# A change to a kernel

A Trainium2 kernel in raw Bass for eight cores. Each change is traced through the code before it is run; then its result is given, and at the end why.

## The inputs

From the reference program:

~~~python
kernel_name = 'mk_seq_postln_d2_jaxref_1024_09e852'
~~~

The reference program's inputs, by name, type and shape, before any split over the cores:

~~~text
L0_attn_x: float32 [8, 2048, 1024]
L0_attn_wq: float32 [1024, 256]
L0_attn_bq: float32 [256]
L0_attn_wqc: float32 [256, 896]
L0_attn_bqc: float32 [896]
L0_attn_wqr: float32 [1024, 128]
L0_attn_bqr: float32 [128]
L0_attn_wkv: float32 [1024, 256]
L0_attn_bkv: float32 [256]
L0_attn_wkr: float32 [1024, 128]
L0_attn_bkr: float32 [128]
L0_attn_wkc: float32 [256, 896]
L0_attn_bkc: float32 [896]
L0_attn_wv: float32 [256, 1024]
L0_attn_bv: float32 [1024]
L0_attn_wo: float32 [1024, 1024]
L0_attn_bo: float32 [1024]
L0_ffn_Wg: float32 [1024, 32]
L0_ffn_W1: float32 [32, 1024, 512]
L0_ffn_W2: float32 [32, 512, 1024]
L0_ffn_W3: float32 [32, 1024, 512]
L0_ffn_Ws1: float32 [1024, 1024]
L0_ffn_Ws2: float32 [1024, 1024]
L0_ffn_Ws3: float32 [1024, 1024]
L1_attn_wq: float32 [64, 1024]
L1_attn_wk: float32 [64, 1024]
L1_attn_wv: float32 [64, 1024]
L1_attn_wo: float32 [1024, 64]
L1_ffn_w_gate: int32 [3072, 1024]
L1_ffn_w_up: int32 [3072, 1024]
L1_ffn_w_down: int32 [1024, 3072]
~~~

## The kernel

This version passes the check below. Parts that the changes do not touch are left out, as marked.

~~~python
import math
import numpy as np
import ml_dtypes
import concourse.bass as bass
import concourse.mybir as mybir
from concourse.bass import IndirectOffsetOnAxis
from concourse.bass_utils import run_bass_kernel_spmd
F32 = mybir.dt.float32
BF16 = mybir.dt.bfloat16
I32 = mybir.dt.int32
U32 = mybir.dt.uint32
U8 = mybir.dt.uint8
AF = mybir.ActivationFunctionType
ALU = mybir.AluOpType
AX = mybir.AxisListType
# ... lines 16 to 26 left out
FIRST = [0]
for _c, _dd in UNITS:
    FIRST.append(FIRST[-1] + 4 * (_c + 1))
NSTEP = FIRST[-1]
STEP = []
for _u, (_c, _dd) in enumerate(UNITS):
    for _kb in range(4 * (_c + 1)):
        STEP.append((_u, _c, _dd, _kb))
MASKED = [0]
for _u, _c, _dd, _kb in STEP:
    MASKED.append(MASKED[-1] + (_kb >= 4 * _c))
NE = 5
PAIR_LAST = {FIRST[8 * _c + 8] // 2 - 1: _c for _c in range(NCH)}
SUMMED = [0]
for _p in range(NSTEP // 2):
    SUMMED.append(SUMMED[-1] + (_p not in PAIR_LAST))
SH0, SH1, FF0, NPASS = 0, 33, 34, 40
# ... lines 44 to 49 left out
SWI = [(SH0, c) for c in range(NCH)] + [(1 + e, None) for e in range(EXP)] \
# ... lines 51 to 55 left out
def source(p):
    if p in (SH0, SH1):
# ... lines 58 to 61 left out
def loads(p):
    if source(p)[0] in ("sh", "direct"):
        return [("wd", p, i) for i in range(6)]
    return [("wl", p)]
# ... lines 66 to 73 left out
def outproj_items(tt):
    out = []
    for hf in range(2):
        out += [([("op", tt, hf, i)], i == 3) for i in range(4)]
        out[-1][0].append(("oe", tt, hf))
    return out
def router_items(tt):
    return [([("tp", tt, 0, 0)], False), ([("tp", tt, 0, 1), ("te", tt, 0)], True),
            ([("tp", tt, 1, 0)], False), ([("tp", tt, 1, 1), ("te", tt, 1)], True),
            ([("rt", tt, 0), ("xt", tt)], False), ([("rt", tt, 1), ("rl", tt)], True),
            ([("rm", tt), ("re", tt)], True)]
def norm_one(c):
    ta, tb, tc, td = [4 * c + i for i in range(4)]
    op = {tt: outproj_items(tt) for tt in (ta, tb, tc, td)}
    rt = {tt: router_items(tt) for tt in (ta, tb, tc, td)}
    for i in range(3):
        op[tc][i][0].append(("L1", ta, i))
        rt[ta][2 * i][0].append(("L1", tc, i))
    op[tc][5][0].append(("L2", ta))
    op[tc][6][0].append(("L3", ta))
    op[td][2][0].append(("L2", tb))
    op[td][4][0].append(("L3", tb))
# ... lines 96 to 108 stand in the diff
    def put(g, *items):
        fixed.setdefault(g, []).extend(items)
    put(12, *[("N", 3, 0, h) for h in range(2)], ("NQ", 3))
    put(14, *[("N", 3, 1, h) for h in range(2)])
    put(15, ("NM", 3))
    put(3, ("B", 2))
    put(18, ("lwo",))
# ... lines 116 to 126 stand in the diff
    for c in range(NCH):
        e = FIRST[8 * c + 8]
        put(e + 2, ("SE", c), ("EV", 8 * c + 7))
        if c < 3:
            for i in range(4):
                put(e + 3 + i, ("RQ", c, i))
            put(e + 7, ("HL", c))
    queue, held, spread, credit = [], False, [], 0.0
    for g in range(NSTEP + 3):
        if g < NSTEP:
            seq.append(("S", g))
        if g >= 3:
            seq.append(("X", g - 3))
            if g % 2 == 0:
# ... lines 141 to 147 stand in the diff
            it = spread.pop(0)
            seq += [it, ("NO",) + it[1:]]
            if not spread:
                queue += norm_one(it[1])
        elif queue and (credit >= 1.0 or spread):
            items, closed = queue.pop(0)
            credit -= 1.0
            seq += items
            held = not closed
    for items, closed in queue:
        seq += items
def tail_steps(seq):
    def flat(slots):
        return [it for items, closed in slots for it in items]
    def gu(c, m):
        return [("gu", SH0, c, m)]
    def up(c, m):
        return [("up", SH0, c, m)]
    def dn(c, m):
        return [("dn", SH0, c, 2 * m), ("dn", SH0, c, 2 * m + 1)]
    def rows(tt):
        return [("tp", tt, 0, 0), ("tp", tt, 0, 1), ("te", tt, 0), ("tp", tt, 1, 0), ("tp", tt, 1, 1), ("te", tt, 1),
                ("xt", tt)]
    def logits(tt):
        return [("rt", tt, 0), ("rt", tt, 1), ("rl", tt)]
    def fold(tt):
        return [("rm", tt), ("re", tt)]
# ... lines 175 to 202 stand in the diff
def expert_steps(seq):
    late = loads(AFTER[0])
    for e in range(EXP):
        for m in range(4):
            seq.append(("eg", e, m))
            if e and m < 3:
                seq += [("ed", e - 1, 2 * m), ("ed", e - 1, 2 * m + 1), ("sc", 3 * (e - 1) + m)]
            if e + 1 < EXP and m < 3:
                b = 3 * (e + 1) + m
                seq.append(("tr", b))
                if b + NXG < NBLK:
                    seq.append(("gt", b + NXG))
            if e and m == 2:
                late += loads(AFTER[e]) if e in AFTER and AFTER[e] < FF0 else []
                if e == 27:
                    seq += [("lx2", c) for c in range(3)]
            take = 1 + m % 2
            seq += late[:take]
            late = late[take:]
    return late
def combine_steps(seq, late):
    for c in range(NCH):
        for m in range(4):
            seq.append(("gu", SH1, c, m))
# ... lines 227 to 231 left out
            else:
# ... lines 233 to 235 left out
                if (c, m) == (1, 1):
                    seq += late + loads(AFTER[31])
                if (c, m) == (2, 0):
                    seq += loads(AFTER[32])
    for tt in range(12, 16):
        combine_tile(seq, tt)
    seq += loads(AFTER[SH1])
    seq += [("Q", 0), ("M2b", 15), ("t2", 14), ("kv", 13), ("kv", 14), ("t2", 15), ("Q", 1), ("My", 15),
            ("kv", 15), ("en",), ("Q", 2), ("LM", 0), ("LM", 1), ("Q", 3)]
def combine_tile(seq, tt):
    for hf in range(2):
        seq.append(("dc", tt, hf))
        n = 2 * tt + hf + NYR
        if n < 32:
            seq.append(("yl", n))
    seq.append(("M2a", tt))
    if tt >= 1:
        seq.append(("M2b", tt - 1))
    if tt >= 2:
        seq.append(("t2", tt - 2))
    if tt >= 3:
        seq.append(("kv", tt - 3))
def last_steps(seq):
# ... lines 259 to 267 left out
    for i, (p, c) in enumerate(FFN_UNITS):
        for m in range(4):
            seq.append(("gu", p, c, m))
            tt = 4 * c + 4 + m
            if p == FF0 and c < 3:
                if m >= 2:
                    seq.append(("t3", tt - 2))
                seq += out(tt)
                if m:
                    seq.append(("N2b", tt - 1))
            if p == FF0 + 1 and c < 3:
                seq += [[("N2b", 4 * c + 7), ("t3", 4 * c + 6)], [("t3", 4 * c + 7)], [], []][m]
            if i:
                q, b = FFN_UNITS[i - 1]
                seq += [("dn", q, b, 2 * m), ("dn", q, b, 2 * m + 1)]
                if q == NPASS - 1:
                    seq.append(("Za", 4 * b + m))
                    if 4 * b + m:
                        seq.append(("Zb", 4 * b + m - 1))
                if m == 3 and b == 3 and q in AFTER:
                    seq += loads(AFTER[q])
    for t in range(4):
        seq += [("dn", NPASS - 1, 3, 2 * t), ("dn", NPASS - 1, 3, 2 * t + 1), ("Za", 12 + t), ("Zb", 11 + t)]
    seq.append(("Zb", 15))
def build_sequence():
    seq = []
    for c in range(NCH):
        seq += [("A", c, m) for m in (4, 5)] + [("RP", c, nm) for nm in "qk"] \
            + [("A", c, m) for m in range(4)] + [("G7", c)] + ([("B", c - 2)] if c >= 2 else [])
        if c + 2 < NCH:
            seq.append(("lx", c + 2))
        if c == 1:
            seq += [("cast", 0), ("cast", 1)]
        for j in range(8):
            seq.append(("V", c, j))
            if c and j % 2:
                seq.append(("N", c - 1, j // 4, j // 2 % 2))
        if c:
            seq += [("NQ", c - 1), ("NM", c - 1)]
        for i in range(14):
            seq.append(("C", c, i))
# ... lines 309 to 316 left out
class SelfSem:
# ... lines 318 to 321 left out
    def mark(self, instr):
        self.n += 1
        return instr.then_inc(self.handle, 1)
    def wait(self):
        self.eng.wait_ge(self.handle, self.n)
class Kern:
    def __init__(self):
# ... lines 329 to 351 left out
        din("diagsel", [128, 8]); din("ones", [128, 128])
# ... lines 353 to 374 left out
        self.diagsel = sb("diagsel_s", [128, 8], F32)
# ... lines 376 to 380 left out
        self.nr = sb("nr", [128, 8], F32)
        self.diag = sb("diag", [128, 8], F32)
        self.mhalf = sb("mhalf", [128, 1], F32)
# ... lines 384 to 402 left out
    def memory(self):
# ... lines 404 to 426 left out
        self.hot = [f(190464 + 1024 * i, 256).rearrange("p (s n) -> p s n", s=2) for i in range(2)]
# ... lines 428 to 467 left out
    def bank(self, slot, n=1):
        b = BANK[slot]
        return self.psum[:, b * 512:(b + n) * 512]
# ... lines 471 to 475 left out
    def use(self, key):
        slot, n = self.filled[key]
        return self["full_" + slot], n, self["free_" + slot], slot
    def stats(self, tt):
        return self.st[:, (tt % 4) * 24:(tt % 4) * 24 + 24]
def pass_end(p):
    if SH0 < p < SH1:
        return ("ed", p - 1, 5)
    return ("dc", 15, 1) if p == SH1 else ("dn", p, 3, 7)
# ... lines 485 to 490 left out
def wait_pass(K, eng, p):
    if BEFORE[p] is not None:
        full, n, free, slot = K.use(pass_end(BEFORE[p]))
# ... lines 494 to 498 left out
        full, n, free, slot = K.use(("op", 15, 1))
        eng.wait_ge(full, n)
    elif p == 3:
        eng.wait_ge(K["score"], NSTEP)
        full, n, free, slot = K.use(("gu", SH0, 2, 3))
# ... lines 504 to 509 left out
    slot = "b%d" % ((28 * c + order) % 6)
    n, free, full = K.take(slot, ("A", c, m))
# ... lines 512 to 523 left out
        full, n, evacuated, slot = K.use(("A", c, 1))
        t.wait_ge(evacuated, n)
    slot = "b%d" % ((28 * c + 6 + j) % 6)
    n, free, full = K.take(slot, ("V", c, j))
# ... lines 528 to 540 left out
        full, n, evacuated, slot = K.use(("A", c, 3))
        t.wait_ge(evacuated, n)
    slot = "b%d" % ((28 * c + 14 + i) % 6)
    n, free, full = K.take(slot, ("C", c, i))
# ... lines 545 to 551 left out
def pe_norms(K, t, c, w, h):
    slot = "f7" if c == 3 else fslot(w)
    if h == 0:
        n, free, full = K.take(slot, ("N", c, w))
# ... lines 556 to 565 left out
def pe_bound(K, t, c):
    n, free, full = K.take("f7", ("B", c))
    t.wait_ge(free, n)
    t.wait_ge(K["diag"], c + 1)
    t.matmul(K.bank("f7")[:, 0:8], K.ones, K.diag, start=True, stop=True).then_inc(full, 1)
def pe_score(K, t, g):
    u, c, dd, kb = STEP[g]
# ... lines 573 to 587 left out
    u, c, dd, kb = STEP[g]
# ... lines 589 to 602 left out
    u, c, dd, kb = STEP[2 * pair]
    if dd == 0 and kb == 0:
        n, free, full = K.take("f6", ("SM", c))
# ... lines 606 to 615 left out
def pe_broadcast(K, t, c, dd):
    slot = "f7" if c < 3 else fslot(dd)
    n, free, full = K.take(slot, ("BC", c, dd))
# ... lines 619 to 625 left out
def pe_outproj(K, t, tt, hf, i):
# ... lines 627 to 629 left out
    if r == 0 and hf == 0 and i == 0:
        for dd in (6, 7):
            full, n, normed, slot = K.use(("BC", c, dd))
            t.wait_ge(normed, n)
    slot = filler(tt, hf)
    if i == 0:
        n, free, full = K.take(slot, ("op", tt, hf))
# ... lines 637 to 646 left out
    slot = filler(tt, hf)
    if i == 0:
        n, free, full = K.take(slot, ("tp", tt, hf))
# ... lines 650 to 659 left out
    slot = filler(tt, tt)
    if i == 0:
        n, free, full = K.take(slot, ("rt", tt))
# ... lines 663 to 672 left out
def pe_table(K, t, j):
    c, i = j // 8, j % 8
    slot = filler(4 * c, 1)
    if i == 0:
        n, free, full = K.take(slot, ("tb", c))
        t.wait_ge(free, n)
    t.wait_ge(K["hot"], j + 1)
    for q in range(2):
        mm = t.matmul(K.bank(slot)[:, 0:192], K.hot[j % 2][:, q, :], K.val[j % 2][:, q, :, :],
# ... lines 682 to 684 left out
    slot = filler(tt, tt + 1)
    n, free, full = K.take(slot, ("rm", tt))
# ... lines 687 to 690 left out
def pe_prefix(K, t, c):
    slot = filler(4 * c, 0)
    n, free, full = K.take(slot, ("pf", c))
# ... lines 694 to 704 left out
    full, n, free, slot = K.use(("A", c, m))
# ... lines 706 to 712 left out
    full, n, free, slot = K.use(("C", c, i))
# ... lines 714 to 716 left out
    a.activation(dst, K.bank(slot), AF.Gelu, bias=b[:, m:m + 1]).then_inc(free, 1)
# ... lines 718 to 721 left out
def act_exp(K, a, g):
    u, c, dd, kb = STEP[g]
    a.wait_ge(K["score"], g + 1)
    if dd == 0 and kb == 0:
        full, n, copied, slot = K.use(("B", c))
# ... lines 727 to 736 left out
    a.activation(K.E[g % NE][:, :, 128 * j:512], ps[:, :, 128 * j:512], AF.Exp,
                 bias=K.negmb[:, c * 8 + dd:c * 8 + dd + 1], scale=0.125).then_inc(K["exp"], 1)
def act_route(K, a, c):
    a.wait_ge(K["rsub"], c + 1)
    a.activation(K.sub, K.sub, AF.Exp)
    a.activation(K.t4, K.t4, AF.Exp).then_inc(K["rexp"], 1)
def rsqrt_guess(K, v, own, x, half, r):
    bits = r.bitcast(I32)
    v.tensor_scalar(half, x, -0.5, None, ALU.mult)
    own.mark(v.tensor_scalar(bits, x.bitcast(I32), 1, None, ALU.arith_shift_right))
    own.wait()
    own.mark(v.tensor_scalar(bits, bits, -1.0, RSQRT_MAGIC, ALU.mult, ALU.add))
def rsqrt_steps(K, v, own, n, half, r, a):
    own.wait()
    for _ in range(n):
        own.mark(v.tensor_tensor(a, r, r, ALU.mult))
        own.wait()
        own.mark(v.tensor_tensor(a, a, half, ALU.mult))
# ... lines 755 to 763 stand in the diff
    if c == 0 and nm == "q":
        v.wait_ge(K["bias"], 16 * 4)
    if nm == "q":
        v.wait_ge(K["cs%d" % (c % 2)], 32 * (c // 2 + 1))
    v.wait_ge(full, n)
    if c:
        v.wait_ge(K["g7"], 2 * c)
    ps, sin, r, x = K.bank(slot), K.sin[c % 2], K.rot[nm], K.rope[nm]
    v.scalar_tensor_tensor(r[0:64, :], ps[64:128, :], K.bA[64:128, m:m + 1], sin[64:128, :], ALU.add, ALU.mult)
    v.scalar_tensor_tensor(r[64:128, :], ps[0:64, :], K.bA[0:64, m:m + 1], sin[0:64, :], ALU.add, ALU.mult)
    v.scalar_tensor_tensor(x, ps, K.bA[:, m:m + 1], K.cos[c % 2], ALU.add, ALU.mult).then_inc(free, 1)
    v.wait_ge(free, n)
    v.tensor_tensor(x, x, r, ALU.add).then_inc(K["roped"], 1)
def dve_value(K, v, c, j):
    tt, hf = 4 * c + j // 2, j % 2
    full, n, free, slot = K.use(("V", c, j))
    v.wait_ge(full, n)
    v.tensor_tensor(K.v[:, tt, 4 * hf:4 * hf + 4, :], K.bank(slot).rearrange("p (d n) -> p d n", d=4),
                    K.bv_b[:, hf * 512:(hf + 1) * 512].rearrange("p (d n) -> p d n", d=4),
                    ALU.add).then_inc(free, 1)
def dve_square(K, v, c, dd):
    if dd < 7:
        full, n, free, slot = K.use(("C", c, dd))
        v.wait_ge(free, n)
    else:
        v.wait_ge(K["g7"], 2 * c + 2)
    if c and dd == 0:
        full, n, free, slot = K.use(("N", c - 1, 1))
# ... lines 792 to 824 stand in the diff
    v.tensor_copy(K.negmb[:, c * 8:(c + 1) * 8], K.bank(slot)[:, 0:8]).then_inc(free, 1)
def dve_mask(K, v, g):
    u, c, dd, kb = STEP[g]
    j = kb - 4 * c
    e = K.E[g % NE][:, :, 128 * j:128 * j + 128]
    v.wait_ge(K["exp"], g + 1)
    v.tensor_tensor(e, e, K.tri.rearrange("p (i n) -> p i n", i=1).broadcast_to([128, 2, 128]),
                    ALU.mult).then_inc(K["msk"], 1)
def dve_evac(K, v, u):
    c, dd = UNITS[u]
    v.wait_ge(K["ctx"], FIRST[u + 1])
    if u >= 8:
        full, n, normed, slot = K.use(("BC", c - 1, dd))
        v.wait_ge(normed, n)
    v.tensor_copy(K.cx[:, dd, :], K.bank("d%d" % (4 + u % 2))).then_inc(K["cxe"], 1)
def dve_sums(K, v, c):
    full, n, free, slot = K.use(("SM", c))
    v.wait_ge(full, n)
# ... lines 843 to 850 left out
    v.tensor_tensor(rec[:, a:512], ps[0:64, a:512], rec[:, a:512], ALU.add).then_inc(free, 1)
def dve_recip(K, v, c, i):
    full, n, free, slot = K.use(("SM", c))
# ... lines 854 to 856 left out
def dve_split(K, v, own, c):
    v.wait_ge(K["rcp"], 4 * c + 4)
    if c:
        full, n, free, slot = K.use(("BC", c - 1, 7))
        v.wait_ge(full, n)
    own.mark(v.tensor_copy(K.hl[0:64, :], K.rec[:, :]))
    own.wait()
    v.tensor_tensor(K.hl[64:128, :], K.rec[:, :], K.hl[0:64, :], ALU.subtract).then_inc(K["hl"], 1)
def dve_norm(K, v, c, dd):
    full, n, free, slot = K.use(("BC", c, dd))
    v.wait_ge(full, n)
    v.wait_ge(K["cxe"], 8 * c + dd + 1)
    v.tensor_tensor(K.q[:, c, dd, :], K.cx[:, dd, :], K.bank(slot), ALU.mult).then_inc(free, 1)
def dve_bias(K, v, own):
    own.mark(v.memset(K.bo2, 0.0))
    own.wait()
    v.wait_ge(K["bo"], 16)
    own.mark(v.tensor_copy(K.bo2[0:1, :], K.bo_f))
    own.wait()
    v.tensor_tensor(K.bo2[32:33, :], K.bo_f, K.bo2[0:1, :], ALU.subtract).then_inc(K["bo2"], 1)
def dve_outproj(K, v, tt, hf):
    full, n, free, slot = K.use(("op", tt, hf))
# ... lines 879 to 882 left out
    v.tensor_tensor(y, y, K.bank(slot), ALU.add).then_inc(free, 1)
    v.wait_ge(free, n)
    v.bn_stats(K.stats(tt)[:, 6 * hf:6 * hf + 6], y).then_inc(K["st"], 1)
def dve_norm1_stats(K, v, own, tt, part):
    s = K.st[:, (tt % 4) * 24:(tt % 4) * 24 + 48].rearrange("p (t w) -> p t w", t=2)
    x, half, a, r = (s[:, :, i:i + 1] for i in (14, 15, 16, 17))
    own.wait()
    if part == 0:
# ... lines 891 to 893 left out
        own.mark(op)
        own.wait()
        own.mark(v.tensor_scalar(x, s[:, :, 13:14], LNEPS, None, ALU.add))
        own.wait()
        rsqrt_guess(K, v, own, x, half, r)
    if part == 1:
        rsqrt_steps(K, v, own, 2, half, r, a)
    if part == 2:
        rsqrt_steps(K, v, own, 1, half, r, a)
        own.mark(v.scalar_tensor_tensor(s[:, :, 18:19], s[:, :, 12:13], -1.0, r, ALU.mult, ALU.mult))
def dve_norm1_row(K, v, own, tt):
    s = K.stats(tt)
    own.wait()
    if tt >= 2:
        v.wait_ge(K["xn%d" % (tt % 2)], 16 * (tt // 2))
    v.tensor_scalar(K.xb[tt % 2], K.y[:, tt, :], s[:, 17:18], s[:, 18:19], ALU.mult, ALU.add).then_inc(K["xb1"], 1)
def dve_norm1_y(K, v, own, tt):
# ... lines 911 to 913 left out
    else:
        own.wait()
    y = K.y[:, tt, :]
    v.tensor_scalar(y, y, s[:, 17:18], s[:, 18:19], ALU.mult, ALU.add).then_inc(K["yn1"], 1)
def dve_transpose32(K, v, tt, hf):
    full, n, free, slot = K.use(("tp", tt, hf))
# ... lines 920 to 931 left out
        full, n, free, slot = K.use(("tp", tt, hf))
# ... lines 933 to 936 left out
def act_norm1_row(K, a, tt):
    if tt == 12:
        full, n, copied, slot = K.use(("tb", 2))
# ... lines 940 to 944 left out
    full, n, free, slot = K.use(("tp", tt, 1))
# ... lines 946 to 952 left out
        full, n, free, slot = K.use(("tp", tt, hf))
# ... lines 954 to 956 left out
    full, n, free, slot = K.use(("rt", tt))
# ... lines 958 to 962 left out
def dve_slots(K, v, own, c):
    full, n, free, slot = K.use(("pf", c))
    v.wait_ge(full, n)
    pr = K.bank(slot)[:, 0:128].rearrange("p (t o e) -> p t o e", t=4, o=1)
    v.tensor_tensor(K.tmp.rearrange("p (t r e) -> p t r e", t=4, r=4),
                    K.oh.rearrange("p (t r e) -> p t r e", t=4, r=4),
                    pr.broadcast_to([128, 4, 4, 32]), ALU.mult).then_inc(free, 1)
    v.wait_ge(free, n)
    own.mark(v.reduce_sum(K.pos.rearrange("p (s o) -> p s o", o=1),
                          K.tmp.rearrange("p (s e) -> p s e", s=16), axis=AX.X))
    if c < 3:
        own.mark(v.reduce_sum(K.mtot.rearrange("p (e o) -> p e o", o=1),
                              K.M.rearrange("p (t e) -> p e t", t=4), axis=AX.X))
    v.wait_ge(K["rexp"], c + 1)
    own.mark(v.reduce_sum(K.se.rearrange("p (t o) -> p t o", o=1),
                          K.sub.rearrange("p (t e) -> p t e", t=4), axis=AX.X))
    own.wait()
    if c < 3:
        own.mark(v.tensor_tensor(K.mrun, K.mrun, K.mtot, ALU.add))
    own.mark(v.tensor_scalar(K.jj, K.pos, 128.0, None, ALU.is_ge))
    own.mark(v.reciprocal(K.se, K.se))
    own.wait()
    own.mark(v.scalar_tensor_tensor(K.jj, K.pos, 256.0, K.jj, ALU.is_ge, ALU.add))
    v.tensor_tensor(K.wt.rearrange("p (t r) -> p t r", t=4), K.t4.rearrange("p (t r) -> p t r", t=4),
                    K.se.rearrange("p (t o) -> p t o", o=1).broadcast_to([128, 4, 4]), ALU.mult)
    own.wait()
    v.scalar_tensor_tensor(K.blk, K.ixf, 3.0, K.jj, ALU.mult, ALU.add)
    v.scalar_tensor_tensor(K.lane, K.jj, -128.0, K.pos, ALU.mult, ALU.add).then_inc(K["slot"], 1)
def dve_place(K, v, j):
# ... lines 992 to 999 left out
    v.tensor_tensor(K.hot[j % 2], lane.broadcast_to([128, 2, 128]), one.broadcast_to([128, 2, 128]),
                    ALU.is_equal)
    for q in range(2):
        s = 2 * i + q
        v.tensor_scalar(K.val[j % 2][:, q, 0, :], K.iota[:, 0:NBLK], K.blk[:, s:s + 1],
                        K.number[:, 16 * c + s:16 * c + s + 1], ALU.is_equal, ALU.mult)
        op = v.tensor_scalar(K.val[j % 2][:, q, 1, :], K.iota[:, 0:NBLK], K.blk[:, s:s + 1],
                             K.wt[:, s:s + 1], ALU.is_equal, ALU.mult)
    op.then_inc(K["hot"], 1)
def dve_table(K, v, own, c):
    full, n, free, slot = K.use(("tb", c))
# ... lines 1011 to 1015 left out
    prior, m, added, s = K.use(("tb", c - 1))
    v.wait_ge(added, m)
    v.tensor_tensor(K.tab, K.tab, new, ALU.add).then_inc(free, 1)
# ... lines 1019 to 1022 left out
    own.mark(v.tensor_scalar(empty, K.tab[:, 0, :], 0.0, float(BIG), ALU.is_equal, ALU.mult))
    own.wait()
    own.mark(v.scalar_tensor_tensor(empty, K.tab[:, 0, :], -1.0, empty, ALU.add, ALU.add))
    own.wait()
    own.mark(v.tensor_copy(K.pair, empty))
    own.wait()
    v.tensor_scalar(K.token, K.pair, 2, None, ALU.arith_shift_right).then_inc(K["tabs"], 1)
def dve_logits(K, v, tt):
    full, n, free, slot = K.use(("rm", tt))
    v.wait_ge(full, n)
    v.tensor_copy(K.lgc[:, (tt % 4) * 32:(tt % 4) * 32 + 32], K.bank(slot)[:, 0:32]).then_inc(free, 1)
def dve_choose(K, v, own, c):
    for r in range(4):
        full, n, free, slot = K.use(("rm", 4 * c + r))
# ... lines 1037 to 1039 left out
    own.mark(op)
    own.wait()
# ... lines 1042 to 1046 left out
    own.mark(op)
# ... lines 1048 to 1052 left out
    own.wait()
    own.mark(v.tensor_copy(K.ixf.rearrange("p (t r) -> p t r", t=4),
                           K.ix8.rearrange("p (t e) -> p t e", t=4)[:, :, 0:4]))
    own.wait()
    own.mark(v.tensor_tensor(K.oh.rearrange("p (s e) -> p s e", s=16),
# ... lines 1058 to 1060 left out
    own.wait()
    own.mark(v.reduce_sum(K.tmp[:, 0:128].rearrange("p (t e) -> p t e", t=4),
                          K.oh.rearrange("p (t r e) -> p t e r", t=4, r=4), axis=AX.X))
    own.wait()
    v.tensor_copy(K.M, K.tmp[:, 0:128]).then_inc(K["M"], 1)
def pe_gate_up(K, t, p, c, m):
    s = SET[p]
    if m == 0:
        t.wait_ge(K[LOADED[p][0]], LOADED[p][1])
        if p == SH0:
# ... lines 1071 to 1080 left out
    slot = "p%d" % (m % 2)
    n, free, full = K.take(slot, ("gu", p, c, m))
# ... lines 1083 to 1092 left out
def pe_down(K, t, p, c, j):
    s, hb = SET[p], K.h[HSLOT[p, c]]
    r, hf = j // 2, j % 2
    if j == 0:
        t.wait_ge(K[LOADED[p][3]], LOADED[p][2])
        for m in (2, 3):
            full, n, multiplied, slot = K.use(("gu", p, c, m))
            t.wait_ge(multiplied, n)
    slot = "d%d" % (4 + hf)
    n, free, full = K.take(slot, ("dn", p, c, j))
# ... lines 1103 to 1110 left out
def pe_down_combine(K, t, tt, hf):
    c, r, i = tt // 4, tt % 4, 2 * tt + hf
    s, hb = SET[SH1], K.h[HSLOT[SH1, c]]
    if r == 0 and hf == 0:
        t.wait_ge(K[LOADED[SH1][3]], LOADED[SH1][2])
        for m in (2, 3):
            full, n, multiplied, slot = K.use(("gu", SH1, c, m))
            t.wait_ge(multiplied, n)
    slot = "d%d" % (4 + hf)
    n, free, full = K.take(slot, ("dc", tt, hf))
# ... lines 1121 to 1136 left out
    slot = "p%d" % (m % 2)
    n, free, full = K.take(slot, ("eg", e, m))
# ... lines 1139 to 1154 left out
    slot = "d%d" % (4 + hf)
    n, free, full = K.take(slot, ("ed", e, j))
# ... lines 1157 to 1162 left out
    slot = fslot(b)
    n, free, full = K.take(slot, ("tr", b))
# ... lines 1165 to 1171 left out
    slot = "d%d" % (4 + tt % 2) if norm == 3 and tt < 4 else fslot(tt)
    n, free, full = K.take(slot, ("t%d" % norm, tt))
# ... lines 1174 to 1180 left out
    slot = fslot(tt)
    n, free, full = K.take(slot, ("kv", tt))
# ... lines 1183 to 1192 left out
    slot = "d%d" % (4 + c % 2)
    n, free, full = K.take(slot, ("Q", c))
# ... lines 1195 to 1203 left out
    n, free, full = K.take("p0", ("en",))
# ... lines 1205 to 1213 left out
    slot = fslot(hf)
    n, free, full = K.take(slot, ("LM", hf))
# ... lines 1216 to 1221 left out
    slot = lslot(tt, hf)
    n, free, full = K.take(slot, ("ou", tt, hf))
# ... lines 1224 to 1230 left out
def act_gate(K, a, p, c, m):
    full, n, free, slot = K.use(("gu", p, c, m))
    a.wait_ge(full, n)
    if p == SH0 and c < 2 and m == 0:
# ... lines 1235 to 1239 left out
    full, n, free, slot = K.use(("eg", e, m))
# ... lines 1241 to 1244 left out
    full, n, free, slot = K.use(("tr", b))
# ... lines 1246 to 1252 left out
    full, n, free, slot = K.use(("ed", e, j))
# ... lines 1254 to 1267 left out
    full, n, free, slot = K.use(("t3", tt - 2) if tt >= 2 else ("t2", tt + 14))
# ... lines 1269 to 1277 left out
    full, n, free, slot = K.use(("t%d" % norm, tt))
# ... lines 1279 to 1282 left out
    full, n, free, slot = K.use(("Q", c))
# ... lines 1284 to 1287 left out
    full, n, free, slot = K.use(("LM", 1))
# ... lines 1289 to 1297 left out
def dve_up(K, v, p, c, m):
    full, n, free, slot = K.use(("gu", p, c, m))
    v.wait_ge(K["silu"], silu_count((p, c), m))
    hb = K.h[HSLOT[p, c]][:, m, :]
    v.tensor_tensor(hb, hb, K.bank(slot, 2)[:, 512:1024], ALU.mult).then_inc(free, 1)
def dve_down(K, v, p, c, j):
    full, n, free, slot = K.use(("dn", p, c, j))
    tt, hf = 4 * c + j // 2, j % 2
    y = K.y[:, tt, hf * 512:(hf + 1) * 512]
    if p == SH0:
# ... lines 1308 to 1312 left out
    else:
        f, m, added, s = K.use(("dn", p - 1, c, j))
        v.wait_ge(added, m)
    v.wait_ge(full, n)
    if p >= FF0:
        v.scalar_tensor_tensor(y, K.bank(slot), INVQ * INVQ, y, ALU.mult, ALU.add).then_inc(free, 1)
    else:
        v.tensor_tensor(y, y, K.bank(slot), ALU.add).then_inc(free, 1)
# ... lines 1321 to 1323 left out
def dve_expert_up(K, v, e, m):
    full, n, free, slot = K.use(("eg", e, m))
    v.wait_ge(K["silu"], silu_count((e + 1, None), m))
    hb = K.h[HSLOT[e + 1, None]][:, m, 0:CAP]
    v.tensor_tensor(hb, hb, K.bank(slot, 2)[:, 512:512 + CAP], ALU.mult).then_inc(free, 1)
def dve_expert_down(K, v, e, j):
# ... lines 1330 to 1332 left out
    full, n, free, slot = K.use(("ed", e, j))
# ... lines 1334 to 1340 left out
    v.tensor_scalar(K.og[b % NOG][:, 0:512], K.bank(slot), K.tab[:, 1, b:b + 1], None,
                    ALU.mult).then_inc(free, 1)
def dve_combine(K, v, tt, hf):
    full, n, free, slot = K.use(("dc", tt, hf))
    f, m, added, s = K.use(("dn", SH0, tt // 4, 2 * (tt % 4) + hf))
# ... lines 1346 to 1348 left out
    v.tensor_tensor(y, y, K.bank(slot), ALU.add).then_inc(free, 1)
    v.wait_ge(free, n)
    v.bn_stats(K.stats(tt)[:, 6 * hf:6 * hf + 6], y).then_inc(K["st"], 1)
def dve_linear_out(K, v, tt, hf):
    full, n, free, slot = K.use(("ou", tt, hf))
# ... lines 1354 to 1356 left out
    v.tensor_tensor(y, y, K.bank(slot), ALU.add).then_inc(free, 1)
# ... lines 1358 to 1368 left out
def dve_norm_row(K, v, tt, norm):
# ... lines 1370 to 1373 left out
        full, n, free, slot = K.use(prior)
        v.wait_ge(full, n)
    v.tensor_scalar(K.xb2[tt % 2], K.y[:, tt, :], s[:, 17:18], s[:, 18:19], ALU.mult,
                    ALU.add).then_inc(K["row%d" % norm], 1)
def dve_keyval(K, v, tt):
    full, n, free, slot = K.use(("kv", tt))
# ... lines 1380 to 1382 left out
    full, n, free, slot = K.use(("en",))
# ... lines 1384 to 1386 left out
    full, n, free, slot = K.use(("LM", 0))
    v.wait_ge(full, n)
    v.tensor_copy(K.l1m[:, 0:512], K.bank(slot)[0:64, :]).then_inc(free, 1)
def dve_final(K, v, tt):
# ... lines 1391 to 1393 left out
    v.tensor_scalar(y, y, s[:, 17:18], s[:, 18:19], ALU.mult, ALU.add).then_inc(K["outv"], 1)
def pool_rstd(K, g, own, tt, norm):
# ... lines 1396 to 1409 left out
    own.mark(g.tensor_scalar(s[:, 14:15], s[:, 13:14], LNEPS, None, ALU.add))
    own.wait()
    own.mark(g.tensor_tensor(s[:, 17:18], s[:, 14:15], K.mhalf, ALU.pow))
    own.wait()
    g.tensor_scalar(s[:, 18:19], s[:, 12:13], s[:, 17:18], -1.0, ALU.mult, ALU.mult).then_inc(K["rs"], 1)
def tensor_program(K, t):
    for it in SEQ:
        kind, at = it[0], it[1:]
# ... lines 1418 to 1423 left out
        elif kind == "N":
            pe_norms(K, t, *at)
        elif kind == "B":
# ... lines 1427 to 1429 left out
        elif kind == "X":
# ... lines 1431 to 1433 left out
        elif kind == "BC":
# ... lines 1435 to 1443 left out
        elif kind == "pf":
            pe_prefix(K, t, *at)
        elif kind == "hot":
            pe_table(K, t, *at)
        elif kind == "gu":
            pe_gate_up(K, t, *at)
        elif kind == "dn":
# ... lines 1451 to 1459 left out
        elif kind in ("t2", "t3"):
# ... lines 1461 to 1471 left out
def scalar_program(K, a):
    for it in SEQ:
        kind, at = it[0], it[1:]
# ... lines 1475 to 1482 left out
        elif kind == "RX":
            act_route(K, a, *at)
        elif kind == "L2" and at[0] >= 12:
# ... lines 1486 to 1490 left out
        elif kind == "gu":
# ... lines 1492 to 1502 left out
        elif kind in ("N2b", "Ny"):
            act_norm_y(K, a, at[0], 3)
        elif kind in ("t2", "t3"):
            act_rows_back(K, a, at[0], int(kind[1]))
        elif kind == "Q":
            act_query(K, a, *at)
        elif kind == "LM" and at[0] == 1:
            act_linear_map(K, a)
        elif kind == "Zb":
            act_final(K, a, *at)
def vector_program(K, v):
    own = SelfSem(v, K["dve"])
    v.memset(K.mrun, 0.0)
    for it in SEQ:
        kind, at = it[0], it[1:]
        if kind == "RP":
            dve_rope(K, v, *at)
            if at == (2, "k"):
                dve_bias(K, v, own)
        elif kind == "V":
            dve_value(K, v, *at)
        elif kind == "C" and at[1] < 7:
            dve_square(K, v, *at)
# ... lines 1526 to 1534 stand in the diff
            if STEP[at[0]][3] >= 4 * STEP[at[0]][1]:
                dve_mask(K, v, *at)
        elif kind == "EV":
            dve_evac(K, v, *at)
        elif kind == "SE":
            dve_sums(K, v, *at)
        elif kind == "RQ":
            dve_recip(K, v, *at)
        elif kind == "HL":
            dve_split(K, v, own, *at)
        elif kind == "NO":
            dve_norm(K, v, *at)
        elif kind == "oe":
            dve_outproj(K, v, *at)
        elif kind == "L1":
            dve_norm1_stats(K, v, own, *at)
        elif kind == "L2" and at[0] < 12:
            dve_norm1_row(K, v, own, *at)
        elif kind == "L3":
# ... lines 1554 to 1562 left out
        elif kind == "R2":
            dve_choose(K, v, own, *at)
        elif kind == "R3":
            dve_slots(K, v, own, *at)
        elif kind == "pl":
            dve_place(K, v, *at)
        elif kind == "tb":
            dve_table(K, v, own, *at)
        elif kind == "up" or (kind == "gu" and at[0] != SH0):
            dve_up(K, v, *at)
        elif kind == "dn":
# ... lines 1574 to 1580 left out
        elif kind in ("M2a", "N2a", "Za"):
            dve_aggregate(K, v, at[0], {"M": 2, "N": 3, "Z": 4}[kind[0]])
# ... lines 1583 to 1589 left out
            dve_linear_map(K, v)
        elif kind == "ou":
            dve_linear_out(K, v, *at)
        elif kind == "Zb":
            dve_final(K, v, *at)
def pool_input(K, g, c):
    x = K.d["xt"][c].rearrange("p (k n) -> p k n", k=8)
    for i in range(2):
        g.dma_start(K.xt[c % 2][:, 4 * i:4 * i + 4, :],
                    x[:, 4 * i:4 * i + 4, :]).then_inc(K["xt%d_%d" % (c % 2, i)], 16)
def pool_square(K, g, c, dd):
    if dd < 7:
        full, n, free, slot = K.use(("C", c, 7 + dd))
        g.wait_ge(free, n)
    else:
        g.wait_ge(K["g7"], 2 * c + 1)
    if c and dd == 0:
        full, n, free, slot = K.use(("N", c - 1, 0))
# ... lines 1608 to 1616 stand in the diff
    if i == 0:
        g.wait_ge(K["slot"], 4)
        for j in range(2):
            g.wait_ge(K["xn%d" % j], 128)
            g.wait_ge(K["x1s%d" % j], 128)
    if i == 3:
        g.wait_ge(K["tabs"], 1)
    if i == 4:
        full, n, free, slot = K.use(("gu", SH0, 3, 3))
        g.wait_ge(full, n)
    g.memset(K.xg[i], 0.0).then_inc(K["xgz"], 1)
def pool_gather(K, g, b):
    if b == 0:
        for i in range(3):
            pool_clear(K, g, i)
        g.wait_ge(K["tabs"], 1)
    if b in (3, 4, 5):
        pool_clear(K, g, b)
# ... lines 1635 to 1637 left out
        full, n, free, slot = K.use(("tr", b - NXG))
        g.wait_ge(full, n)
    g.indirect_dma_start(K.xg[b % NXG], None, K.xn1, IndirectOffsetOnAxis(K.token[:, b:b + 1], 0),
                         bounds_check=K.edge["rows"], oob_is_err=False).then_inc(K["xg%d" % (b % NXG)], 16)
def pool_scatter(K, g, b):
    for hf in range(2):
        full, n, evacuated, slot = K.use(("ed", b // 3, 2 * (b % 3) + hf))
# ... lines 1645 to 1648 left out
def pool_weights(K, g, p, i):
    s, (kind, w) = SET[p], source(p)
    if p == SH0 and i in (0, 4):
        full, n, free, slot = K.use(("op", 7 if i == 0 else 11, 1))
# ... lines 1653 to 1661 left out
    s, (kind, w) = SET[p], source(p)
# ... lines 1663 to 1672 left out
def gpsimd_program(K, g):
    own = SelfSem(g, K["pool"])
    K.edge = {"rows": g.to_reg(S - 1), "pairs": g.to_reg(4 * S - 1)}
    wA = K.d["wA"]
    for m in (4, 5, 0, 1, 2, 3):
        g.dma_start(K.wA[:, m], wA[m].rearrange("p (k n) -> p k n", k=8)).then_inc(K["wA%d" % m], 16)
        if m == 4:
            pool_input(K, g, 0)
    g.dma_start(K.wv, K.d["wv"].rearrange("p (k n) -> p k n", k=2)).then_inc(K["wv"], 16)
    g.dma_start(K.wc["k"], K.d["wkc"].rearrange("p (k n) -> p k n", k=2)).then_inc(K["wkc"], 16)
    g.dma_start(K.wc["q"], K.d["wqc"].rearrange("p (k n) -> p k n", k=2)).then_inc(K["wqc"], 16)
    pool_input(K, g, 1)
    own.mark(g.memset(K.mhalf, -0.5))
    for it in SEQ:
        kind, at = it[0], it[1:]
        if kind == "lx":
            full, n, free, slot = K.use(("A", at[0] - 2, 3))
            g.wait_ge(full, n)
            pool_input(K, g, at[0])
        elif kind == "C" and at[1] >= 7:
# ... lines 1693 to 1698 stand in the diff
                g.wait_ge(full, n)
            g.dma_start(K.wo, K.d["wo"].rearrange("p (k n) -> p k n", k=8)).then_inc(K["wo"], 16)
        elif kind == "cast":
            pool_cast(K, g, *at)
        elif kind == "gt":
            pool_gather(K, g, *at)
        elif kind == "sc":
            pool_scatter(K, g, *at)
        elif kind == "wd":
            pool_weights(K, g, *at)
        elif kind == "wl" and source(at[0])[0] == "ffn":
            pool_ffn_weights(K, g, *at)
        elif kind == "wl1":
            pool_linear_weights(K, g)
        elif kind in ("M2a", "N2a", "Za"):
            pool_rstd(K, g, own, at[0], {"M": 2, "N": 3, "Z": 4}[kind[0]])
def sync_rope_tables(K, s, c):
    s.dma_start(K.cos[c % 2], K.d["ropecos"][:, c * 512:(c + 1) * 512]).then_inc(K["cs%d" % (c % 2)], 16)
    s.dma_start(K.sin[c % 2], K.d["ropesin"][:, c * 512:(c + 1) * 512]).then_inc(K["cs%d" % (c % 2)], 16)
def sync_constants(K, s):
# ... lines 1719 to 1723 left out
    s.dma_start(K.diagsel, d["diagsel"]).then_inc(K["const"], 16)
# ... lines 1725 to 1739 left out
        full, n, free, slot = K.use(("C", 3, 13))
# ... lines 1741 to 1747 left out
def sync_last_rows_in(K, s, tt):
    full, n, normed, slot = K.use(("BC", 3, 2 * (tt - 12) + 1))
    s.wait_ge(normed, n)
    full, n, normed, slot = K.use(("BC", 3, 2 * (tt - 12)))
    s.wait_ge(normed, n)
    s.dma_start(K.y[:, tt, :], K.d["xr"][tt * 128:(tt + 1) * 128, :]).then_inc(K["ly3_%d" % (tt - 12)], 16)
def sync_weights(K, s, p):
    wait_pass(K, s, p)
    k = STAGED.index(p - 1)
    s.wait_ge(K["cast%d" % (k % 2)], 16 * (k // 2 + 1))
    s.dma_start(K.w13f[SET[p]], K.stage[k][:, 0:8192]).then_inc(K[LOADED[p][0]], 16)
    s.dma_start(K.w2f[SET[p]], K.stage[k][:, 8192:12288]).then_inc(K[LOADED[p][3]], 16)
def sync_tokens(K, s, c, again):
    if not again:
        s.wait_ge(K["score"], FIRST[31] + 4 * (c + 1))
# ... lines 1763 to 1765 left out
        full, n, free, slot = K.use(("ed", 26, 5))
# ... lines 1767 to 1778 left out
        full, n, free, slot = K.use(("dc", (i - NYR) // 2, (i - NYR) % 2))
# ... lines 1780 to 1784 left out
def sync_program(K, s):
# ... lines 1786 to 1792 left out
    for it in SEQ:
        kind, at = it[0], it[1:]
# ... lines 1795 to 1801 left out
        elif kind == "L2":
# ... lines 1803 to 1826 left out
    K = Kern()
# ... lines 1828 to 1846 left out
def prep_shared(inputs):
# ... lines 1848 to 1858 left out
    out["bA"] = np.ascontiguousarray(np.stack([a["bkv"][0:128], a["bkv"][128:256], a["bq"][0:128],
                                               a["bq"][128:256], a["bqr"], a["bkr"]], axis=1))
# ... lines 1861 to 1865 left out
    emb = np.concatenate([freqs, freqs], axis=1)
# ... lines 1867 to 1875 left out
    out["normsel"] = np.concatenate([np.tile(r < 16, (128, 1)), np.tile(r >= 16, (128, 1))], axis=1).astype(bf)
# ... lines 1877 to 1880 left out
    dd = np.arange(8)[None, :]
    out["diagsel"] = (p == 32 * (dd % 4) + 16 * (dd // 4)).astype(f)
# ... lines 1883 to 1887 left out
    out["wex"] = np.stack([np.concatenate([tiles(w["W1"][e], 8), tiles(w["W3"][e], 8),
                                           tiles(w["W2"][e], 4)], axis=1) for e in range(EXP)])
    cut = [slice(512 * i, 512 * (i + 1)) for i in range(6)]
    out["wsh"] = np.stack([np.concatenate([tiles(w["Ws1"][:, c], 8), tiles(w["Ws3"][:, c], 8),
                                           tiles(w["Ws2"][c], 4)], axis=1) for c in cut[:2]])
    gate, up = (np.asarray(inputs["L1_ffn_w_" + nm]).T for nm in ("gate", "up"))
    down = np.asarray(inputs["L1_ffn_w_down"]).T
    out["wff"] = np.stack([np.concatenate([tiles(gate[:, c], 8), tiles(up[:, c], 8),
                                           tiles(down[c], 4)], axis=1) for c in cut]).astype(np.int32)
    l1 = {nm: np.asarray(inputs["L1_attn_" + nm], f).T for nm in ("wq", "wk", "wv", "wo")}
    out["l1wq"] = tiles(l1["wq"], 8)
    out["l1wkv"] = tiles(np.concatenate([l1["wk"], l1["wv"]], axis=1), 8)
    out["l1wo"] = np.ascontiguousarray(l1["wo"])
    return out
def kernel(**inputs):
    x = np.asarray(inputs["L0_attn_x"], np.float32)
    shared = prep_shared(inputs)
    K = build_program()
    in_maps = []
    for c in range(8):
# ... lines 1908 to 1911 left out
        in_maps.append(m)
    res = run_bass_kernel_spmd(K.nc, in_maps, core_ids=list(range(8)))
    return np.stack([np.asarray(r["y_out"]) for r in res.results], axis=0)
~~~

## The check

Each version is built for the chip and then run in the instruction-level simulator with its race detector on. The run must end, and the outputs must be finite and agree with the reference within bounds. A version can fail by a data race, a semaphore race, a deadlock, NaN or inf, wrong values, a read of memory that it has not written, or a refusal by the build. The simulator fills memory that was never written with NaN and refuses most reads of bytes that still belong to an earlier tile.

## Change 1, to the kernel above

~~~diff
--- before.py
+++ after.py
@@ -96,13 +96,20 @@
     for late, tt in ((tb, tc), (tc, td)):
         rt[late][4][0].append(("L2", tt))
         rt[late][5][0].append(("L3", tt))
+    if c:
+        op[tb][0][0].insert(0, ("R2", c - 1))
+        op[tb][4][0].insert(0, ("R3", c - 1))
+        op[tb][6][0].append(("pl", 8 * c - 8))
+        op[tb][7][0].append(("pl", 8 * c - 7))
+        op[tb] = op[tb][:4] + [([("RX", c - 1), ("pf", c - 1)], True)] + op[tb][4:] + slot_table(c - 1)
     out = op[ta] + op[tb] + op[tc] + op[td] + rt[ta] + rt[tb] + rt[tc] + rt[td]
-    out += [([("R2", c)], True), ([], True), ([("RX", c), ("pf", c)], True), ([], True), ([("R3", c)], True)]
-    j = 8 * c
-    out += [([("pl", j), ("pl", j + 1)], True)]
-    for i in range(0, 6, 2):
-        out += [([("hot", j + i), ("pl", j + i + 2), ("hot", j + i + 1), ("pl", j + i + 3)], False)]
-    return out + [([("hot", j + 6), ("hot", j + 7), ("tb", c)], True)]
+    if c == 2:
+        out += [([("R2", c)], True), ([], True), ([], True), ([("RX", c), ("pf", c)], True), ([], True)]
+        out += [([("R3", c)], True), ([], True), ([("pl", 8 * c), ("pl", 8 * c + 1)], True)] + slot_table(c)
+    return out
+def slot_table(c):
+    out = [([("hot", 8 * c + i)] + ([("pl", 8 * c + i + 2)] if i < 6 else []), False) for i in range(7)]
+    return out + [([("hot", 8 * c + 7), ("tb", c)], True)]
 PACE = 0.9
 def attention_steps(seq):
     fixed = {}
@@ -116,11 +123,13 @@
     put(24, ("B", 3))
     put(19, ("cast", 2))
     put(22, ("cast", 3))
-    for k in range(4, 14):
+    for k in range(4, 10):
         put(46 + 25 * (k - 4), ("cast", k))
-    put(285, *[("wd", SH0, i) for i in range(6)])
-    put(296, ("cast", 14))
-    put(320, ("cast", 15))
+    put(188, *[("wd", SH0, i) for i in range(4)])
+    for k in range(10, 13):
+        put(206 + 25 * (k - 10), ("cast", k))
+    put(270, ("wd", SH0, 4), ("wd", SH0, 5))
+    put(288, ("cast", 13))
     for u in range(31):
         if u % 8 != 7:
             put(FIRST[u + 1] + 2, ("EV", u))
@@ -141,7 +150,7 @@
                 seq.append(("SM", (g - 4) // 2))
         seq += fixed.get(g, [])
         for c in range(3):
-            if g == FIRST[8 * c + 8] + 8:
+            if g == FIRST[8 * c + 8] + 10:
                 spread = [("BC", c, dd) for dd in range(8)]
         credit = min(credit + PACE, 2.0)
         if spread and not held:
@@ -175,28 +184,33 @@
     seq += [("lt", c) for c in range(3)]
     seq += [("RQ", 3, i) for i in range(4)] + [("HL", 3)] + gu(0, 0) + gu(0, 1)
     for dd in range(8):
-        seq += [("BC", 3, dd), ("NO", 3, dd)] + (up(0, 0) if dd == 5 else [])
+        seq += [("BC", 3, dd), ("NO", 3, dd)]
         if dd % 2:
             seq += [("ly3", 12 + dd // 2)]
-    seq += up(0, 1) + gu(0, 2)
-    seq += flat(outproj_items(12)) + flat(outproj_items(13)) + loads(1)
-    seq += [("L1", 12, i) for i in range(3)] + up(0, 2) + gu(0, 3)
-    seq += flat(outproj_items(14)) + [("L3", 12), ("L2", 12), ("L3", 13)] + flat(outproj_items(15))
-    seq += loads(2) + rows(12) + [("L2", 13)] + rows(13) + [("L1", 14, i) for i in range(3)] + up(0, 3) + gu(1, 0)
-    seq += logits(12) + [("L3", 14), ("L2", 14)] + fold(12) + logits(13) + [("L3", 15)] + rows(14) + [("L2", 15)]
-    seq += fold(13) + up(1, 0) + gu(1, 1) + rows(15) + logits(14) + fold(14) + logits(15) + up(1, 1) + fold(15)
-    seq += [("R2", 3)] + gu(1, 2) + [("RX", 3), ("pf", 3)] + up(1, 2) + gu(1, 3) + [("R3", 3)]
-    seq += [("pl", 24), ("pl", 25)]
+        if dd == 4:
+            seq += up(0, 0)
+    seq += up(0, 1) + gu(0, 2) + [("cast", 14)] + loads(1)
+    seq += flat(outproj_items(12)) + up(0, 2) + gu(0, 3) + flat(outproj_items(13))
+    seq += [("L1", 12, i) for i in range(3)] + up(0, 3) + gu(1, 0)
+    seq += flat(outproj_items(14)) + [("L3", 12), ("L2", 12), ("L3", 13)] + dn(0, 0) + flat(outproj_items(15))
+    seq += loads(2) + rows(12) + [("L2", 13)] + dn(0, 1) + rows(13) + [("L1", 14, i) for i in range(3)]
+    seq += up(1, 0) + gu(1, 1) + logits(12) + [("L3", 14), ("L2", 14)] + dn(0, 2) + fold(12) + logits(13)
+    seq += [("L3", 15)] + up(1, 1) + dn(0, 3) + fold(13) + rows(14) + [("L2", 15)] + gu(1, 2) + rows(15)
+    seq += logits(14) + up(1, 2) + gu(1, 3) + fold(14) + logits(15) + up(1, 3) + dn(1, 0) + fold(15)
+    seq += [("R2", 3)] + gu(2, 0) + [("RX", 3), ("pf", 3)] + up(2, 0) + gu(2, 1) + [("R3", 3)]
+    seq += [("pl", 24), ("pl", 25)] + up(2, 1) + gu(2, 2)
     for j in range(24, 32):
         seq += [("hot", j)] + ([("pl", j + 2)] if j < 30 else [])
-    seq += up(1, 3) + dn(0, 0) + [("tb", 3)] + [("gt", b) for b in range(4)]
-    seq += dn(0, 1) + dn(0, 2) + dn(0, 3)
-    for c in (2, 3):
-        for m in range(4):
-            seq += gu(c, m) + up(c, m) + dn(c - 1, m)
-        if c == 2:
-            seq += loads(3)
-    seq += [("gt", 4), ("gt", 5)]
+        if j == 25:
+            seq += up(2, 2) + gu(2, 3)
+        if j == 27:
+            seq += up(2, 3) + dn(1, 1)
+        if j == 29:
+            seq += dn(1, 2) + dn(1, 3)
+    seq += [("tb", 3)] + [("gt", b) for b in range(4)] + loads(3)
+    for m in range(4):
+        seq += gu(3, m) + up(3, m) + dn(2, m)
+    seq += [("gt", 4), ("gt", 5), ("cast", 15)]
     seq += dn(3, 0) + dn(3, 1) + dn(3, 2) + dn(3, 3)
     for b in range(3):
         seq += [("tr", b), ("gt", b + NXG)]
@@ -755,9 +769,6 @@
         own.wait()
         own.mark(v.scalar_tensor_tensor(r, a, 1.5, r, ALU.add, ALU.mult))
         own.wait()
-def rsqrt(K, v, own, x, half, r, a):
-    rsqrt_guess(K, v, own, x, half, r)
-    rsqrt_steps(K, v, own, 3, half, r, a)
 def dve_rope(K, v, c, nm):
     m = 4 if nm == "q" else 5
     full, n, free, slot = K.use(("A", c, m))
@@ -792,33 +803,12 @@
         v.wait_ge(full, n)
     x = K.k[:, c, dd, :]
     v.tensor_tensor(K.sq[:, 8 + dd, :], x, x, ALU.mult).then_inc(K["sqk"], 1)
-def dve_query_norms(K, v, own, c):
-    full, n, free, slot = K.use(("N", c, 0))
+def dve_norm_max(K, v, c, w):
+    full, n, free, slot = K.use(("N", c, w))
     v.wait_ge(full, n)
-    own.mark(v.reduce_max(K.nr[:, 0:1], K.bank(slot), axis=AX.X))
-    own.wait()
-    v.tensor_scalar(K.nr[:, 1:2], K.nr[:, 0:1], 1.0, None, ALU.mult).then_inc(free, 1)
-def dve_bound(K, v, own, c):
-    full, n, free, slot = K.use(("N", c, 1))
-    v.wait_ge(full, n)
-    own.mark(v.reduce_max(K.nr[:, 2:3], K.bank(slot), axis=AX.X))
-    own.wait()
     if c:
-        v.tensor_tensor(K.nr[:, 3:4], K.nr[:, 3:4], K.nr[:, 2:3], ALU.max).then_inc(free, 1)
-    else:
-        v.tensor_copy(K.nr[:, 3:4], K.nr[:, 2:3]).then_inc(free, 1)
-    v.wait_ge(free, n)
-    own.mark(v.tensor_tensor(K.nr[:, 4:5], K.nr[:, 1:2], K.nr[:, 3:4], ALU.mult))
-    own.wait()
-    own.mark(v.tensor_scalar(K.nr[:, 4:5], K.nr[:, 4:5], 1e-20, None, ALU.max))
-    own.wait()
-    rsqrt(K, v, own, K.nr[:, 4:5], K.nr[:, 5:6], K.nr[:, 6:7], K.nr[:, 7:8])
-    own.mark(v.tensor_scalar(K.nr[:, 6:7], K.nr[:, 6:7], K.nr[:, 4:5], -0.125, ALU.mult, ALU.mult))
-    own.wait()
-    if c:
-        full, n, free, slot = K.use(("B", c - 1))
-        v.wait_ge(full, n)
-    v.tensor_scalar(K.diag, K.diagsel, K.nr[:, 6:7], None, ALU.mult).then_inc(K["diag"], 1)
+        v.wait_ge(K["diag"], c)
+    v.reduce_max(K.nr[:, 2 * w:2 * w + 1], K.bank(slot), axis=AX.X).then_inc(free, 1)
 def dve_negmb(K, v, c):
     full, n, free, slot = K.use(("B", c))
     v.wait_ge(full, n)
@@ -1526,9 +1516,9 @@
             if at[1] == 6:
                 dve_square(K, v, at[0], 7)
         elif kind == "NQ":
-            dve_query_norms(K, v, own, *at)
+            dve_norm_max(K, v, at[0], 0)
         elif kind == "NM":
-            dve_bound(K, v, own, *at)
+            dve_norm_max(K, v, at[0], 1)
         elif kind == "B":
             dve_negmb(K, v, *at)
         elif kind == "S":
@@ -1608,9 +1598,33 @@
         g.wait_ge(full, n)
     x = K.q[:, c, dd, :]
     g.tensor_tensor(K.sq[:, dd, :], x, x, ALU.mult).then_inc(K["sqq"], 1)
+def pool_bound(K, g, own, c):
+    for w in range(2):
+        full, n, free, slot = K.use(("N", c, w))
+        g.wait_ge(free, n)
+    nr = lambda i: K.nr[:, i:i + 1]
+    if c:
+        own.mark(g.tensor_tensor(nr(3), nr(3), nr(2), ALU.max))
+    else:
+        own.mark(g.tensor_copy(nr(3), nr(2)))
+    own.wait()
+    own.mark(g.tensor_tensor(nr(4), nr(0), nr(3), ALU.mult))
+    own.wait()
+    own.mark(g.tensor_scalar(nr(4), nr(4), 1e-20, None, ALU.max))
+    own.wait()
+    own.mark(g.tensor_tensor(nr(5), nr(4), K.mhalf, ALU.pow))
+    own.wait()
+    own.mark(g.tensor_scalar(nr(6), nr(5), nr(4), -0.125, ALU.mult, ALU.mult))
+    own.wait()
+    if c:
+        full, n, free, slot = K.use(("B", c - 1))
+        g.wait_ge(full, n)
+    g.tensor_scalar(K.diag, K.diagsel, nr(6), None, ALU.mult).then_inc(K["diag"], 1)
 def pool_cast(K, g, k):
     if k >= 2:
         g.wait_ge(K["cast%d" % (k % 2)], 16 * (k // 2))
+    if k == 14:
+        g.wait_ge(K["ly3_1"], 16)
     g.dma_start(K.stage[k], K.d["wex"][STAGED[k]],
                 max_dma_last_dim=4096).then_inc(K["cast%d" % (k % 2)], 16)
 def pool_clear(K, g, i):
@@ -1693,6 +1707,8 @@
             pool_square(K, g, at[0], at[1] - 7)
             if at[1] == 13:
                 pool_square(K, g, at[0], 7)
+        elif kind == "NM":
+            pool_bound(K, g, own, *at)
         elif kind == "lwo":
             for w in range(2):
                 full, n, free, slot = K.use(("N", 3, w))
~~~

### Trace

1. The diff, in order.
 - `norm_one`: chunk c-1's R2, RX/pf, R3, pl, hot and tb move into chunk c's `op[tb]`; chunk 2 also runs its own at the end. Filler bank; `K.hot/val`, `K.lgc`.
 - `attention_steps`: casts and SH0 `wd` loads are re-timed; BC spread starts at +10.
 - `tail_steps`: reordering of gu/up/dn among outproj, router and table; cast 14 and 15 move here.
 - `rsqrt` removed. `dve_query_norms` and `dve_bound` become `dve_norm_max`; the bound moves to `pool_bound` (`K.nr`, `K.mhalf`, `K.diag`).
 - `pool_cast(14)` waits `ly3_1`. Dispatch lines follow.

2. Operands of `pool_bound`. All are SBUF, so the Trainium skill's rule that GpSimd cannot touch PSUM is met; VectorE reads the bank in `dve_norm_max`. `ALU.pow` with `K.mhalf` and a pointer-then-immediate `tensor_scalar` are forms `pool_rstd` already issues. `K.mhalf` is written by `own.mark(g.memset(K.mhalf, -0.5))`, and the first `own.wait()` in `pool_bound` covers that count before the pow. Columns: w=0 writes nr 0, w=1 writes nr 2; 3 to 6 are Pool's own; nothing reads 1 or 7. Value: nr4 · nr4^-0.5 · -0.125, the old formula.

3. Could VectorE overwrite nr 0 or 2 while Pool reads? For c=0 there is no wait and no earlier reader. For c=1 VectorE waits `diag` ≥ 1, incremented by Pool's last instruction of bound 0, which follows own-waits on the reads of nr 0 and 2. For c=3 it waits 3. Pool in turn waits both N `free` counts. Next, nr 6: the final diag write reads it with no own mark, and bound c+1 writes it again. Between them Pool waits N(c+1) `free`, which VectorE raises only after `diag` ≥ c+1. Ordered. nr 3, 4 and 5 sit behind own-waits. `K.diag` is rewritten only after B(c-1) `full`, so its matmul has finished.

4. Who orders `diagsel` for Pool? Its DMA increments "const", and the passing VectorE code read it at the same SEQ position. Any wait VectorE held directly or through PE before its reduce is inherited by Pool through N `free`. The removed blocks carried waits on N `full` and on B(c-1) `full`; the first remains in `dve_norm_max`, the second moves to Pool, and `dve_negmb` waits its own bank.

5. Can diag form a cycle? B(0) stands in iteration c=2, before NQ/NM(1); B(1) before NM(2); B(2) at g=3, NM(3) at g=15, B(3) at g=24. Bound 3 waits B(2) `full`, which waits `diag` ≥ 3 from bound 2. Every wait points earlier in SEQ. Pool's N(3) wait at 15 precedes "lwo" at 18.

6. `norm_one(1)`: `op[tb]` becomes slots 0–3 with R2(0) first, then RX/pf, then slots 4–7 with R3(0) put at the front of slot 4, pl 0 in slot 6, pl 1 in slot 7, then the table. Does op(tb,1) take a bank that pf still holds? PE waits pf's free, which R3's first instruction raises; R3 stands before op(tb,1) and its oe, so VectorE does not have to pass the blocked work. R3 waits `rexp`, from an ACT item earlier in SEQ, which waits `rsub` from R2, earlier still.

7. Table for c-1: hot i, pl i+2 for i<6, then hot 6, then hot 7 with tb. Numbers 8c-8 and 8c-7 come from the op slots, so eight are placed and eight consumed. Slots 0–6 are open, so `held` keeps BC out; tb closes. Single buffers: R2(1) follows tb(0) in the queue; R2(2) follows table 1. `K.lgc` for chunk c is written by "re" in `rt`, after R2(c-1) in `op[tb]`.

8. Could BC fall between the closed pf slot and R3, blocking PE on f7 while VectorE waits in NO? FIRST for chunk ends is 32, 96, 192, 320. Spread starts at 42, 106 and 202, and `norm_one(c)` joins the queue only when its spread empties. Chunk 1's RX/pf is its 21st of some 69 slots or earlier, reached near 150 at PACE 0.9, well before 202. For chunk 2 no spread follows. No collision.

9. SH0 loads at 188 and 270. `pool_weights` keeps waits on op(7,1) for i=0 and op(11,1) for i=4. The Pool items skipped are casts, which wait only cast counts, so no ordering is lost. PE reaches both op keys without these weights, so a Pool stall resolves. Cast 14 waits cast0 ≥ 112: seven even casts 0–12 precede it. `ly3_1` comes from Sync's ly3 13, earlier in SEQ.

10. Tail, p0/p1: gu(0,2) after up(0,0); gu(0,3) after up(0,1); gu(1,0) after up(0,2); gu(1,3) after up(1,1); gu(2,0) after up(1,2); gu(2,3) after up(2,1); gu(3,0) after up(2,2). Each bank is freed earlier. dn(0,0) follows up(0,3); dn(1,0) follows up(1,3); dn(2,0) follows up(2,3). If h alternates, gu(2,0) follows dn(0,3) and gu(3,0) follows dn(1,3). `act_gate`'s other waits are left out. SH0's gate order is unchanged, so silu counts hold.

11. dn(1,1) now sits inside the open group hot 24–31. If filler(12,1) were d4 or d5, PE would hang. `filler` is left out, but the old tail placed dn(0,0) after hot 31 and before tb(3), on both PE and VectorE; a shared d bank would have hung there too. Likewise the old gu(0,2) held p0 across outproj 12 until up(0,2), and gu(0,3) held p1 across outproj 14. That leaves the filler outside d4/d5, and outside p0 for tile 12; p1 for tile 12 is not excluded strictly, though tile 14's pair is.

12. Remaining tail: L1(12) follows outproj 13, so stats 12 and 13 exist. loads(3) needs gu(SH0,2,3), issued at j=25. loads(2) follows outproj 15. gt 4 waits gu(3,3), earlier in SEQ. tabs and slot now come after more VectorE work than before, which only adds order. dn(0) adds to y tiles 0–3, normalised long before; dn(3) comes after L3(15).

13. The riskiest new access is Pool's read and VectorE's rewrite of `K.nr`; `v.wait_ge(K["diag"], c)` with the N `free` waits closes it. The table overlap with dn is next, closed by the old ordering. No fault is found; hidden waits in `act_gate` and `dve_down` leave some doubt. A pass is expected.

Verdict before the run: it passes the check (chance of passing: 83 in 100).

### Result

The version was refused by the build.

~~~text
AssertionError: tensor_tensor on nc.gpsimd: max with in0 dt.float32, in1 dt.float32 and out dt.float32 has no Pool-engine datapath: with a floating-point out the Pool engine runs only pow, or add, subtract and mult on floating-point inputs (neuron-cc: NCC_IBIR766 "the Pool engine only supports pow/add/subtract/mult for float TensorTensor", or NCC_IXCG966 / NCC_IXCG083 when in0 is a 32- or 64-bit integer); use nc.vector.tensor_tensor
  line 1854, in build_program: @blk.gpsimd
  line 1856, in _: gpsimd_program(K, g)
  line 1711, in gpsimd_program: pool_bound(K, g, own, *at)
  line 1607, in pool_bound: own.mark(g.tensor_tensor(nr(3), nr(3), nr(2), ALU.max))
~~~

## Trying a fix

The build stops in `gpsimd_program` at line 1711, which calls `pool_bound`; line 1607 there is `own.mark(g.tensor_tensor(nr(3), nr(3), nr(2), ALU.max))`. `K.nr` is declared F32, so both inputs and the output are float, and for that form of `tensor_tensor` the Pool engine runs only pow, add, subtract and mult. The change brought this in when it moved the running key maximum from `dve_bound` to Pool: for c > 0 it kept the tensor-tensor form that VectorE had run. The other two `tensor_tensor` calls of `pool_bound` are mult and pow, which are allowed. The repair must still give max(nr 3, nr 2) in nr 3. Since nr 2 is one value per partition, it can be the pointer scalar of a `tensor_scalar`, the instruction that the 1e-20 floor already uses with max. This keeps the bound on Pool and needs no new wait.

~~~diff
--- before.py
+++ after.py
@@ -1605,5 +1605,5 @@
     nr = lambda i: K.nr[:, i:i + 1]
     if c:
-        own.mark(g.tensor_tensor(nr(3), nr(3), nr(2), ALU.max))
+        own.mark(g.tensor_scalar(nr(3), nr(3), nr(2), None, ALU.max))
     else:
         own.mark(g.tensor_copy(nr(3), nr(2)))
~~~

The refused form is gone; operands, value, mark and waits stay the same, so the `free` and `diag` handshake is untouched. The message names tensor_tensor only, so `tensor_scalar` with max should build. If Pool refuses max there too, the 1e-20 floor falls with it. The build had stopped before the race detector and the value check, so faults in the reordered tail, the re-timed casts or hidden waits could still appear. A pass is more likely than not. Chance of passing: 73 in 100.

The patched version deadlocked.

~~~text
DeadlockException: Deadlock detected!
simulate(): machine quiescent with 5 timeline(s) still parked — deadlock:
  Core 0: ACT waits for PE, PE waits for ACT.
  Core 0: ACT is stuck at I-17237 (EventSemaphore, just before kernel.py:751): score (Sem134) is 44 and must be >= 45. PE I-1004 (Matmult, kernel.py:597) would add 1, but comes 6 instructions after I-998, where PE is stuck; 275 more instructions would add to it.
  Core 0: PE is stuck at I-998 (EventSemaphore, just before kernel.py:637): free_f7 (Sem129) is 9 and must be >= 10. ACT I-18093 (TensorCopy, kernel.py:940) would add 1, but comes 856 instructions after I-17237, where ACT is stuck; 203 more instructions would add to it.
[cut]
~~~

### A second try, on top of the first

The Pool refusal is gone, and a second fault that it hid now shows: a deadlock that also comes from the change. `FIRST[8]` is 32 and `FIRST[9]` is 40, so EV(8) is put at step 42. There `dve_evac` waits, as u >= 8, for the free count of BC(0,0), which VectorE itself raises in NO(0,0). The changed `+ 10` starts the spread at 42 too, after the step's fixed items, so VectorE parks in EV(8) with NO(0,0) behind it. PE fills BC(0,0), then at step 43 waits in BC(0,1) for free_f7 to reach 10. S(44) is never issued, so ACT sees score 44 and not 45. The message's account of VectorE is likely in its cut part. NO(c,0) must precede EV(8c+8); a start at `+ 9` supplies that and keeps the later start.

~~~diff
--- before.py
+++ after.py
@@ -151,5 +151,5 @@
         seq += fixed.get(g, [])
         for c in range(3):
-            if g == FIRST[8 * c + 8] + 10:
+            if g == FIRST[8 * c + 8] + 9:
                 spread = [("BC", c, dd) for dd in range(8)]
         credit = min(credit + PACE, 2.0)
~~~

The spread now starts at 41, 105 and 201, and the evacuations that need its first norm stand at 42, 110 and 210. At 105 an open group of at most four slots can delay it by three steps, which still precedes 110; even a table group clears 210. HL at 39 stays ahead of BC(0,0). PE's work after step 44 is still unrun, so the new table placement and the tail remain the risk. Chance of passing: 72 in 100.

The patched version passed the check.

The passing run confirms both patches together: Pool accepts the pointer-scalar max, and each first norm now precedes the evacuation that waits for it. They cure both faults and give up one step of the later BC start; neither `+ 9` nor the first patch was proven alone. That PE waits in BC(0,1) rests on left-out lines and was stated without saying likely. The patched version was not run on a chip.

## Why change 1 failed

The build rule comes from the message and goes by instruction form as well as by operator: a two-tensor float max has no Pool datapath. Before the change the maximum was `v.tensor_tensor(..., ALU.max)` in `dve_bound`, on VectorE. For c=0 the new branch takes `g.tensor_copy(nr(3), nr(2))`, so the refused call is first emitted at c=1. The runs show that a `tensor_scalar` with max and a per-partition pointer is accepted, as is the 1e-20 floor with an immediate.

The second fault is one of program order. An engine that waits for a count which only its own later instruction raises never moves on. `dve_evac` for a unit of the next chunk waits for the norm of the same dd, and both run on VectorE. Before the change the spread began at +8, step 40 for chunk 0, so NO(0,0) stood ahead of EV(8). The bound that protects it is the length of the next chunk's first unit plus 2: 10, 14 and 18 steps after the chunk's end.

On a chip. The build refuses this version, so no program exists and nothing reaches a chip.

The trace in hindsight. Step 2 passes the operands on memory and on forms that `pool_rstd` already issues. It never takes `ALU.max` as an operator of a Pool `tensor_tensor`. The printed lines of `pool_rstd` give precedent for mult, add and pow.

The printed code gave a warning: before the change every printed ALU max stood on `v`, while the printed Pool `tensor_tensor` calls used `ALU.mult` in `pool_square` and `ALU.pow` in `pool_rstd`. That pattern raises the question; the operator list itself comes from the builder's rules.

Step 8 computes the spread's start at 42 and compares it with the table's slots. It does not set 42 beside `put(FIRST[u + 1] + 2, ("EV", u))`, which gives 42 for u=8 and goes into `seq` ahead of the spread. The wait in `dve_evac` on BC(c-1, dd) was printed, so this deadlock could be read from the code. Step 5 tests for a cycle through `diag` and shows none there; the same test was owed to the other timing that the diff moved.

Step 6's order is right: R2(0) opens slot 0, and R3(0) opens slot 4, after RX/pf. Step 8's "21st of some 69 slots or earlier" is a loose but true bound: RX/pf is the 13th.

To carry over. When a block moves from VectorE to GpSimd, check each instruction's form, ALU operator and dtype as well as its memory: a floating-point `tensor_tensor` on Pool is limited to pow, add, subtract and mult, while a max with a per-partition scalar can go through `tensor_scalar`. When a schedule offset moves, list the waits of every item at the steps it passes or reaches, and check that none waits, directly or through other engines, for a later instruction of its own engine.
